# A change to a kernel

A Trainium2 kernel in raw Bass. Each change is traced through the code before it is run; then its result is given, and at the end why.

## The inputs

The reference program's inputs, by name, type and shape:

~~~text
L0_attn_x: float32 [1, 2048, 256]
L0_attn_W_qkv: float32 [256, 768]
L0_attn_W_o: float32 [256, 256]
L0_ffn_w_gate_up: float32 [2048, 256]
L0_ffn_w_proj: float32 [256, 1024]
L1_attn_Wq: float32 [256, 256]
L1_attn_bq: float32 [256]
L1_attn_Wk: float32 [256, 256]
L1_attn_bk: float32 [256]
L1_attn_Wv: float32 [256, 256]
L1_attn_bv: float32 [256]
L1_attn_Wo: float32 [256, 256]
L1_attn_bo: float32 [256]
L1_ffn_w_gate: float32 [256, 1024]
L1_ffn_w_up: float32 [256, 1024]
L1_ffn_w_down: float32 [1024, 256]
~~~

## The kernel

This version passes the check below. Parts that the changes do not touch are left out, as marked.

~~~python
from collections import namedtuple
from contextlib import ExitStack
import numpy as np
import concourse.bass as bass
from concourse import mybir
F32 = mybir.dt.float32
F32R = mybir.dt.float32r
BF16 = mybir.dt.bfloat16
ALU = mybir.AluOpType
ACT = mybir.ActivationFunctionType
AX = mybir.AxisListType
P = 128
# ... lines 13 to 15 left out
BLK = 512
NB = TOK // BLK
TPB = BLK // P
# ... lines 19 to 25 left out
HG = 4
NG = HEADS // HG
VW = 32
NPAIR = HEADS // 2
HALF = P // 2
# ... lines 31 to 36 left out
RMS_EPS = float(np.finfo(np.float32).eps)
NEG = -3.0e38
# ... lines 39 to 87 left out
def pe_transpose(e, g, s, n, bank):
    e.wait_ge(s.xn, n)
    for k in range(KD):
        for j in range(TPB):
            ins = e.transpose(g.ps[:, bank + k, j * P:(j + 1) * P], g.xn[:, j, k * P:(k + 1) * P], g.ident[:, :])
    ins.then_inc(s.tr, 1)
def act_hi(e, g, s, n, bank, xh=None):
    e.wait_ge(s.tr, n)
    for k in range(KD):
        e.activation((xh or g.xh)[:, k, :], g.ps[:, bank + k, :], ACT.Copy).then_inc(s.xhi, 1)
def dve_lo(e, g, s, n, bank, xh=None, xl=None):
    for k in range(KD):
        e.wait_ge(s.xhi, (n - 1) * KD + k + 1)
        e.tensor_tensor((xl or g.xl)[:, k, :], g.ps[:, bank + k, :], (xh or g.xh)[:, k, :].bitcast(F32),
                        ALU.subtract).then_inc(s.xlo, 1)
def setup_phase(nc, g, a):
    NW = KD * 2 * HID + NCH * D
    C = 512
    with ExitStack() as ctx:
# ... lines 107 to 120 left out
        def _(e):
# ... lines 122 to 130 left out
            e.dma_start(g.tri[:, :], a["tri"]).then_inc(s.xin, 16)
# ... lines 132 to 152 left out
        def _(e):
            e.wait_ge(s.cst, 17)
            for c in range(n):
# ... lines 156 to 158 left out
                e.matmul(g.ps[:, c % 4, :], ones[:, :], ab[:, c * C:(c + 1) * C],
# ... lines 160 to 163 left out
        def _(e):
            e.wait_ge(s.cst, 16)
            e.tensor_copy(g.identb[:, :], g.ident[:, :])
            e.tensor_copy(ones[:, :], g.cst[:, P + BLK:2 * P + BLK]).then_inc(s.cst, 1)
            for c in range(n // 2):
                cs = slice(c * W, (c + 1) * W)
                b = c % 2 * 2
                e.wait_ge(s.sums, 2 * c + 2)
                e.tensor_scalar(sc[:, cs].rearrange("p (b n) -> p b n", b=2), g.ps[:, b:b + 2, :], 1.0 / GROUP, 1e-8,
# ... lines 173 to 198 left out
def ffn_phase(nc, g, name, ternary, out=None, ahead=(), split=None):
# ... lines 200 to 207 left out
    with ExitStack() as ctx:
        s = named(g, nc, name, names)
        def sb(n, shape, dt):
            return ctx.enter_context(nc.sbuf_tensor(f"{name}_{n}", shape, dt))
# ... lines 212 to 232 left out
        xp, hp = [g.xh, g.xl], [hh, hl]
# ... lines 234 to 245 left out
        def _(e):
            def gate_up(b, c):
# ... lines 248 to 252 left out
                for half in range(2):
                    col = half * HID + c * P
                    for k in range(KD):
                        if c == 0 and half == 0 and not is_first(b):
                            e.wait_ge(s.xlo, b * KD - KD + k + 1)
                        for q, (w, x) in enumerate(terms):
                            ins = e.matmul(g.ps[:, slots[c] + half, :], w_up[w][:, k, col:col + P], xp[x][:, k, :],
                                           start=k == 0 and q == 0, stop=k == KD - 1 and q == len(terms) - 1)
                ins.then_inc(s.gu, 1)
            def down(b, u, tiles=range(TPB)):
# ... lines 263 to 265 left out
                for j in tiles:
                    todo = [(i, w, x) for i in range(GCH) for w, x in terms]
                    for q, (i, w, x) in enumerate(todo):
                        ins = e.matmul(g.ps[:, 6 + j // 2, (j % 2) * D:(j % 2 + 1) * D], hp[x][:, u, i, j * P:(j + 1) * P],
                                       w_dn[w][:, u * GCH + i, :], start=u == 0 and q == 0 and j % 2 == 0,
                                       stop=u == 1 and q == len(todo) - 1, skip_group_check=True)
                if j == TPB - 1:
                    ins.then_inc(s.dn if u else s.dnh, 1)
            def down_by_pair(b, u):
                e.wait_ge(s.mul, b * NCH + NCH)
                for i in range(GCH):
                    if i % 2 == 0:
                        e.wait_ge(s.hlo, (b * 2 + u) * PAIR + i // 2 + 1)
                    for j in range(TPB):
                        for q, (w, x) in enumerate(terms):
                            ins = e.matmul(g.ps[:, down_bank(b) + j // 2, (j % 2) * D:(j % 2 + 1) * D],
                                           hp[x][:, u, i, j * P:(j + 1) * P], w_dn[w][:, u * GCH + i, :],
                                           start=u == 0 and i == 0 and q == 0 and j % 2 == 0,
                                           stop=u == 1 and i == GCH - 1 and q == len(terms) - 1, skip_group_check=True)
                ins.then_inc(s.dn if u else s.dnh, 1)
            def squares(b, last):
                e.wait_ge(s.sqc, b * NCH + NCH)
                e.wait_ge(s.mul, last)
                for j in range(TPB):
                    for u in range(2):
                        ins = e.matmul(g.ps[:, TB, j:j + 1], ssq[:, u, j * P:(j + 1) * P], g.one_col[:, :],
                                       start=j == 0 and u == 0, stop=u == 1, skip_group_check=True)
# ... lines 293 to 321 left out
        def _(e):
            def silu(b, c):
# ... lines 324 to 327 left out
                e.activation(sil[:, c % 2, :], g.ps[:, slots[c], :], ACT.Silu).then_inc(s.silu, 1)
# ... lines 329 to 386 left out
        def _(e):
            def multiply(b, c):
# ... lines 389 to 392 left out
                e.tensor_tensor(h32[:, c // GCH, c % GCH, :], sil[:, c % 2, :], g.ps[:, slots[c] + 1, :],
# ... lines 394 to 398 left out
            def choose(b, u, step):
                un = b * 2 + u
                if step == 0:
                    e.wait_ge(s.abs, b * NCH + u * GCH + GCH)
                    if un:
                        e.wait_ge(s.rank, un)
                    e.tensor_tensor(win[:, 0:3, :], ab[:, u, 0:1, :].broadcast_to([P, 3, BLK]), ab[:, u, 1:4, :], ALU.is_ge)
                elif step == 1:
                    e.tensor_tensor(win[:, 3:5, :], ab[:, u, 1:2, :].broadcast_to([P, 2, BLK]), ab[:, u, 2:4, :], ALU.is_ge)
                    e.tensor_tensor(win[:, 5, :], ab[:, u, 2, :], ab[:, u, 3, :], ALU.is_ge).then_inc(s.cmp, 1)
                elif step == 2:
                    e.wait_ge(s.cmp, un + 1)
                    if un:
                        e.wait_ge(s.keep, un * GCH)
                    e.tensor_tensor(rank[:, 0:2, :], win[:, 0:4:3, :], win[:, 1:5:3, :], ALU.add)
                    e.tensor_tensor(rank[:, 2:4, :], win[:, 1:3, :], win[:, 3:5, :], ALU.add).then_inc(s.sum, 1)
                    e.wait_ge(s.sum, un + 1)
                    e.tensor_tensor(rank[:, 0:4:3, :], rank[:, 0:4:3, :], win[:, 2:6:3, :], ALU.add)
                    e.tensor_tensor(rank[:, 1:3, :], rank[:, 1:3, :], win[:, 0:6:5, :], ALU.subtract).then_inc(s.rank, 1)
                else:
                    e.wait_ge(s.rank, un + 1)
# ... lines 420 to 431 left out
            def mean_squares(b):
                e.wait_ge(s.sqs, b + 1)
                e.tensor_scalar(ms[:, :], g.ps[:, TB, 0:TPB], 4.0 / HID, 4.0 * RMS_EPS, ALU.mult, ALU.add).then_inc(s.ms, 1)
            def residual(b):
# ... lines 436 to 438 left out
                for j in range(TPB):
                    xt = g.x[:, ds(b * TPB + j, 1), :].rearrange("p a d -> p (a d)")
                    ins = e.scalar_tensor_tensor(out=xt, in0=g.ps[:, down_bank(b) + j // 2, (j % 2) * D:(j % 2 + 1) * D],
# ... lines 442 to 549 left out
def projections(nc, g, name, rope, a, sb, splits, small):
    NS = 6
# ... lines 552 to 562 left out
    own = sb("parts", [P, NS if rope else NS - 4, 2, BLK], F32R)
    low = slice(HALF // 2, HALF // 2 + 1)
    if rope:
        brow_raw = spare[0:HALF // 2 + 1, 6, :]
# ... lines 567 to 571 left out
    cp = [s.cp0, s.cp1, s.cp2, s.cp3, s.cp4, s.cp5]
# ... lines 573 to 576 left out
    def slot(b, m):
        return (b * NM + m) % NS
    def parts(b, m):
# ... lines 580 to 582 left out
        return own[:, q, :, :] if q < NS - 4 else spare[:, 2 * (q - NS + 4):2 * (q - NS + 5), :].bitcast(F32R)
    def stored(b, m):
        return 16 * ((b * NM + m) // NS + 1)
    def tensor(e, first_products):
        def body(b):
            for m in range(NM):
# ... lines 589 to 592 left out
                for swapped in range(2 if rope else 1):
                    col = swapped * 3 * D + m * P
                    bank = 2 + 2 * (m % 2) + swapped if rope else 2 + m
                    for k in range(KD):
                        if m == 0 and not swapped and not is_first(b):
                            e.wait_ge(s.xlo, b * KD - KD + k + 1)
                        for q, (w, x) in enumerate(terms):
                            ins = e.matmul(g.ps[:, bank, :], wq[w][:, k, col:col + P], xp[x][b % 2][:, k, :],
# ... lines 601 to 608 left out
            for j in range(TPB):
                dst = g.ps[:, 6 + j // 2, (j % 2) * D:(j % 2 + 1) * D]
# ... lines 611 to 625 left out
    def scalar(e):
        def body(b):
            for m in range(NM):
# ... lines 629 to 632 left out
                if b * NM + m >= NS:
                    e.wait_ge(cp[slot(b, m)], stored(b, m) - 16)
                e.activation(parts(b, m)[:, 0, :], z[:, m % 2, :] if rope else g.ps[:, 2 + m, :], ACT.Copy).then_inc(s.p0, 1)
                if m == 2 and not is_last(b):
                    act_hi(e, g, s, b + 1, 0, xh[(b + 1) % 2])
            for v in range(2):
                e.wait_ge(s.v, b * 2 + v + 1)
                e.activation(g.v[:, b * TPB + 2 * v:b * TPB + 2 * v + 2, :, 0:HD],
                             g.ps[:, 6 + v, :].rearrange("p (j h d) -> p j h d", j=2, d=HD), ACT.Copy).then_inc(s.vev, 1)
# ... lines 642 to 647 left out
    def vector(e, first_maxima):
        def rotate(b, m):
# ... lines 650 to 656 left out
            e.scalar_tensor_tensor(out=z[:, m % 2, :], in0=g.ps[:, slot, :], scalar=g.bqk[:, m:m + 1], in1=cs[:, b % 2, 0, :],
# ... lines 658 to 660 left out
            e.scalar_tensor_tensor(out=zb[:, m % 2, :], in0=g.ps[:, slot + 1, :], scalar=g.bqk[:, NM + m:NM + m + 1],
                                   in1=cs[:, b % 2, 1, :], op0=ALU.add, op1=ALU.mult).then_inc(s.za, 1)
        def remainder(b, m):
            e.wait_ge(s.p0, b * NM + m + 1)
            e.tensor_tensor(parts(b, m)[:, 1, :], z[:, m % 2, :] if rope else g.ps[:, 2 + m, :],
# ... lines 666 to 694 left out
        if rope:
            one = g.one_col[0:HALF // 2 + 1, :]
            e.tensor_copy(g.one_row[:, :], one.broadcast_to([HALF // 2 + 1, P]))
            e.tensor_scalar(g.brow[:, :], one.broadcast_to([HALF // 2 + 1, 2 * D]), 0.0, None, ALU.mult).then_inc(s.brow, 1)
# ... lines 699 to 707 left out
    def gpsimd(e):
        e.memset(g.v[:, :, :, HD:HD + 1], 1.0).then_inc(s.vinit, 1)
        def body(b):
            if not is_last(b):
                pool_rstd(e, g, s, b + 1)
            for m in range(NM if rope else 0):
                e.wait_ge(s.za, 2 * (b * NM + m + 1))
                e.tensor_tensor(z[:, m % 2, :], z[:, m % 2, :], zb[:, m % 2, :], ALU.add).then_inc(s.zc, 1)
        for b in range(NB):
            body(b)
    def load_k(e, b):
        for c in range(NM // 2, NM):
            e.wait_ge(cp[slot(b, c)], stored(b, c))
        for sec in range(SECS):
            src = a["qk_scratch"][K_PARTS[sec], 1, :, ds(b * BLK, BLK)].rearrange("(h r d) t -> r d h t", r=2, d=HD)
            for r in range(2):
                row = r * HALF + section(sec)
                e.dma_start(g.kt[row:row + HD, :, ds(b * BLK, BLK)].bitcast(F32), src[r]).then_inc(kl[b], 16)
    def sync(e, first_queries):
        def tables(b):
            for t in range(2):
                e.dma_start(cs[:, b % 2, t, :], a["rope"][t, :, ds(b * BLK, BLK)]).then_inc(tab[b % 2], 16)
        for dst, src in small:
            e.dma_start(dst, src).then_inc(s.sm, 16)
        if rope:
            e.wait_ge(s.wlo, len(pieces))
            tables(0)
        for r in range(2):
            e.dma_start(g.kt[r * HALF + XROW:r * HALF + XROW + g.bias_rows + MROWS, :, :].bitcast(F32),
                        a["kx"][8 - g.bias_rows:].rearrange("x (h r) t -> r x h t", r=2)[r]).then_inc(s.vtab, 16)
        for b in range(NB):
            if rope and b < NB - 1:
                if b:
                    e.wait_ge(s.za, 2 * NM * b)
                else:
                    e.wait_ge(s.brow, 4)
                tables(b + 1)
            for m in range(NM):
                e.wait_ge(s.r1, b * NM + m + 1)
                dst = a["qk_scratch"][:, m // 2, m % 2 * P:(m % 2 + 1) * P, b * BLK:(b + 1) * BLK]
                e.dma_start(dst.rearrange("a p t -> p a t"), parts(b, m).bitcast(F32)).then_inc(cp[slot(b, m)], 16)
                if b == 1 and m == 0:
                    load_k(e, 0)
                if b == 1 and m == 1:
                    first_queries(e, 0)
                if b == 2 and m == 0:
                    first_queries(e, 1)
        first_queries(e, 2)
    def queries_stored(e, b):
        for m in range(NM // 2):
            e.wait_ge(cp[slot(b, m)], stored(b, m))
    def parts_stored(e):
        for n in range(NM * NB - NS, NM * NB):
            e.wait_ge(cp[slot(n // NM, n % NM)], stored(n // NM, n % NM))
    def keys_loaded(e, b):
        if b == 0:
            e.wait_ge(s.vtab, 32)
        e.wait_ge(kl[b], 16 * 2 * SECS)
    def pairs_read(e):
        if rope:
            e.wait_ge(s.za, 2 * NM * NB)
        else:
            e.wait_ge(s.r1, NM * NB)
    def values_read(e):
        e.wait_ge(s.vev, 2 * NB)
        e.wait_ge(s.vinit, 1)
# ... lines 774 to 780 stand in the diff
            return c.enter_context(nc.sbuf_tensor(f"{name}_{n}", shape, dt))
        qt = sb("qt", [P, NPAIR, BLK], F32R)
        g.v = sb("v", [P, NT, HEADS, HD + 1], F32)
        mp = sb("maxima", [P, 2, HG, TPB, NB], F32)
        cneg = sb("cneg", [P, HG, TPB], F32)
        crem = sb("crem", [P, HG, TPB], F32)
        crow = sb("crow", [P, TPB, MROWS * HG], BF16)
        ctt = sb("ct", [MROWS * HG, BLK], F32R)
        with ExitStack() as before:
            kv = projections(nc, g, f"{name}_kv", rope, a, lambda n, shape, dt: sb(f"kv_{n}", shape, dt, before), splits, small)
        mrow = XROW + g.bias_rows
        PB = 3
        osb = sb("o", [P, BLK], F32)
        rinv = sb("rinv", [P, TPB, HG], F32)
        pr = sb("probs", [P, PB, HG, BLK], F32)
        SB, OB = 3, 7
        QLOAD = (2 * SECS + 2) * 16
        STEPS = [(qb, hg) for qb in range(NB) for hg in range(NG)]
        NS = len(STEPS)
        first = [0]
        mbase = [0]
        for qb, _ in STEPS:
            first.append(first[-1] + TPB * (qb + 1))
            mbase.append(mbase[-1] + HG // 2 * TPB * (qb + 1))
        UNITS = first[-1]
        LAG, LEAD = 3, 4
        PLACES = 2 * UNITS + LAG
        AHEAD = (0, 0, 1, 1, 1, 1, 2, 2)
        EARLY = mbase[1] + 2
        def where(unit):
            st = max(i for i in range(NS) if first[i] <= unit)
            return st, unit - first[st]
        def maxima_place(st):
            return max(0, 2 * (first[st] - LEAD))
        def row_place(st):
            return maxima_place(st) + 2
        def out_place(st):
            return 2 * first[st + 1] + LAG + 1
        def due(p):
            for st in range(NS):
                end = maxima_place(st)
                if p < end:
                    begin = maxima_place(st - 1)
                    return mbase[st] + -(-(mbase[st + 1] - mbase[st]) * (p - begin) // (end - begin))
            return mbase[NS]
        def max_item(k):
            st = max(i for i in range(NS) if mbase[i] <= k)
            qb = STEPS[st][0]
            p, rest = divmod(k - mbase[st], TPB * (qb + 1))
            t, c = divmod(rest, qb + 1)
            return st, qb, p, t, c, BLK if c < qb else (t + 1) * P
        def rows_of(h):
            return slice(h % 2 * HALF, h % 2 * HALF + g.krows)
        def key_tile(st, u):
            qb = STEPS[st][0]
            return (TPB * qb + u, u * P) if u < TPB else (u - TPB, 0)
        def pv_halves(off):
            w = BLK - off
            return [(off, off + w // 2), (off + w // 2, BLK)] if w > 2 * P else [(off, BLK), None]
        def slot_bank(r):
            return SB + 2 * (r % 2)
        def ahead(i):
            return range(sum(AHEAD[:i]), sum(AHEAD[:i + 1]))
        block = ctx.enter_context(nc.Block())
        @block.tensor
        def _(e):
            free = [None, None]
            ring = 0
            read = 0
            def open_slot():
                if free[ring % 2] is not None:
                    e.wait_ge(*free[ring % 2])
                elif ring:
                    kv.values_read(e)
                else:
                    kv.pairs_read(e)
                return slot_bank(ring)
            def close_slot(sem, value):
                nonlocal ring
                free[ring % 2] = (sem, value)
                ring += 1
            def max_products(k, bank=None):
                nonlocal read
                st, qb, p, t, c, w = max_item(k)
                hg = STEPS[st][1]
                if k == mbase[st]:
                    if qb == 0:
                        e.wait_ge((s.ql, s.qnext, s.qrest, s.qrest)[hg], QLOAD)
                    else:
                        e.wait_ge(s.ql, QLOAD * (NG * (qb - 1) + hg + 2))
                    if hg == 0:
                        kv.keys_loaded(e, qb)
                own = bank is None
                if own:
                    bank = open_slot()
                elif k:
                    e.wait_ge(s.mx, k)
                pair = hg * HG // 2 + p
                for x in range(2):
                    half = slice(x * HALF, (x + 1) * HALF)
                    for m in range(2 if c == qb else 0):
                        e.matmul(g.ps[:, bank + x, w - P:w], g.tri[half, (2 + m) * P:(3 + m) * P],
                                 g.tri[half, m * P:(m + 1) * P], start=m == 0, stop=False, skip_group_check=True)
                for x in range(2):
                    e.matmul(g.ps[:, bank + x, 0:w], qt[rows_of(x), pair, t * P:(t + 1) * P],
                             g.kt[rows_of(x), pair, c * BLK:c * BLK + w], start=c < qb, stop=True,
                             skip_group_check=c == qb).then_inc(s.amm, 1)
                read += 1
                if own:
                    close_slot(s.mx, read)
            def first_products(i):
                for k in ahead(i):
                    max_products(k, 0)
            def scores(un, half):
                st, u = where(un)
                kt, off = key_tile(st, u)
                hp = STEPS[st][1] * HG // 2 + half
                if u == 0 and half == 0:
# ... lines 899 to 922 stand in the diff
                    return
                lo, hi = cols
                for h in range(HG):
                    ins = e.matmul(g.ps[h * VW:h * VW + HD + 1, OB, lo:hi], g.v[:, kt, STEPS[st][1] * HG + h, :],
                                   pr[:, un % PB, h, lo:hi], start=u == 0 and half == 0, stop=u == tiles - 1,
                                   skip_group_check=True)
                if hi == BLK:
                    ins.then_inc(s.pv, 1)
            def maxima_rows(st):
                e.wait_ge(s.cfin, st + 1)
                psb = g.ps[:, open_slot(), :].bitcast(BF16)
                for t in range(TPB):
                    ins = e.transpose(psb[0:MROWS * HG, t * P:(t + 1) * P], crow[:, t, :], g.identb[:, :])
                ins.then_inc(s.ct, 1)
                close_slot(s.ctc, st + 1)
            def output(st):
                nonlocal read
                e.wait_ge(s.ose, st + 1)
                bank = open_slot()
                for t in range(TPB):
                    ins = e.transpose(g.ps[:, bank, t * P:(t + 1) * P], osb[:, t * P:(t + 1) * P], g.ident[:, :])
                ins.then_inc(s.ot, 1)
                read += 1
                close_slot(s.mx, read)
            kv.tensor(e, first_products)
            for k in range(mbase[1], EARLY):
                max_products(k)
            maxima_rows(0)
            for k in range(EARLY, due(0)):
                max_products(k)
            for p in range(PLACES):
                if p < 2 * UNITS:
                    scores(p // 2, p % 2)
                for k in range(due(p), due(p + 1)):
                    max_products(k)
                for st in range(1, NS):
                    if p == row_place(st):
                        maxima_rows(st)
                for st in range(NS - 1):
                    if p == out_place(st):
                        output(st)
                if p >= LAG:
                    values((p - LAG) // 2, (p - LAG) % 2)
            output(NS - 1)
        @block.vector
        def _(e):
            ring = 0
            read = 0
            def maxima(k, bank=None):
                nonlocal ring, read
                st, qb, p, t, c, w = max_item(k)
                if bank is None:
                    bank = slot_bank(ring)
                    ring += 1
                e.wait_ge(s.amm, 2 * k + 2)
                e.tensor_reduce(mp[:, st % 2, 2 * p:2 * p + 2, t, c], g.ps[:, bank:bank + 2, 0:w], AX.X, ALU.max).then_inc(s.mx, 1)
                read += 1
                if k + 1 == mbase[st + 1]:
                    finish_maxima(st)
            def finish_maxima(st):
                qb = STEPS[st][0]
                e.wait_ge(s.mx, read)
                if st:
                    e.wait_ge(s.cfin, st)
                e.tensor_reduce(cneg[:, :, :].rearrange("p h t -> p (h t)"),
                                mp[:, st % 2, :, :, 0:qb + 1].rearrange("p h t c -> p (h t) c"), AX.X, ALU.max,
                                negate=True).then_inc(s.cm, 1)
            def first_maxima(i):
                for k in ahead(i):
                    maxima(k, 0)
            def normalise(st):
                nonlocal ring, read
                if st == 0:
                    kv.parts_stored(e)
                e.wait_ge(s.ot, st + 1)
                if st == NS - 1:
                    e.wait_ge(s.mx, read)
                po = g.ps[:, slot_bank(ring), :].rearrange("p (t h w) -> p t h w", t=TPB, h=HG)
                e.reciprocal(rinv[:, :, :], po[:, :, :, HD]).then_inc(s.ri, 1)
                e.wait_ge(s.ri, st + 1)
                yv = g.y[:, st * TPB:(st + 1) * TPB, :].rearrange("p t (h d) -> p t h d", h=HG)
                e.tensor_tensor(yv, po[:, :, :, 0:HD], rinv[:, :, :].unsqueeze(3).broadcast_to([P, TPB, HG, HD]),
                                ALU.mult).then_inc(s.mx, 1)
                ring += 1
                read += 1
            kv.vector(e, first_maxima)
            for k in range(mbase[1], EARLY):
                maxima(k)
            ring += 1
            for k in range(EARLY, due(0)):
                maxima(k)
            for p in range(PLACES):
                for k in range(due(p), due(p + 1)):
                    maxima(k)
                for st in range(1, NS):
                    if p == row_place(st):
                        ring += 1
                for st in range(NS - 1):
                    if p == out_place(st):
                        normalise(st)
            normalise(NS - 1)
            e.wait_ge(s.mx, read)
        @block.gpsimd
        def _(e):
# ... lines 1027 to 1033 stand in the diff
                e.tensor_copy(cr[:, 0], whole).then_inc(s.cp, 1)
                e.wait_ge(s.cp, 3 * st + 1)
                e.tensor_tensor(rest, whole, cr[:, 0], ALU.subtract).then_inc(s.cp, 1)
                e.wait_ge(s.cp, 3 * st + 2)
# ... lines 1038 to 1043 stand in the diff
            ring = EARLY - mbase[1]
            def rows(st, bank):
                e.wait_ge(s.ct, st + 1)
                if st:
                    e.wait_ge(s.cdma, 32 * st)
                psb = g.ps[:, bank, :].bitcast(BF16)
                e.activation(ctt[:, :], psb[0:MROWS * HG, 0:BLK], ACT.Copy).then_inc(s.ctc, 1)
            def exps(un, half):
                st, u = where(un)
                off = key_tile(st, u)[1]
                for x in range(2):
                    h = 2 * half + x
                    i = 4 * un + h
                    e.wait_ge(s.st, i + 1)
                    if h == 0 and un >= PB:
                        e.wait_ge(s.pv, un - PB + 1)
                    e.activation(pr[:, un % PB, h, off:BLK], g.ps[:, i % SB, off:BLK], ACT.Exp,
                                 scale=HD ** -0.5).then_inc(s.ex, 1)
            def copy_out(st):
                e.wait_ge(s.pv, first[st + 1])
                if st:
                    e.wait_ge(s.ot, st)
                e.activation(osb[:, :], g.ps[:, OB, :], ACT.Copy).then_inc(s.ose, 1)
            rows(0, slot_bank(ring))
            ring = due(0) - mbase[1] + 1
            for p in range(PLACES):
                if p < 2 * UNITS:
                    exps(p // 2, p % 2)
                ring += due(p + 1) - due(p)
                for st in range(1, NS):
                    if p == row_place(st):
                        rows(st, slot_bank(ring))
                        ring += 1
                for st in range(NS - 1):
                    if p == out_place(st):
                        ring += 1
                    if p == 2 * first[st + 1] + LAG - 1:
                        copy_out(st)
            copy_out(NS - 1)
        @block.sync
        def _(e):
            def load_q(qb, hg, n, loaded):
                pairs, toks = slice(hg // 2, (hg + n) // 2), slice(qb * BLK, (qb + 1) * BLK)
                for sec in range(SECS):
                    src = a["qk_scratch"][Q_PARTS[sec], 0, hg * HD:(hg + n) * HD, toks].rearrange("(h r d) t -> r d h t", r=2, d=HD)
                    for r in range(2):
                        row = r * HALF + sec * HD + (sec == 2) * (g.bias_rows + MROWS)
                        e.dma_start(qt[row:row + HD, pairs, :].bitcast(F32), src[r]).then_inc(loaded, 16)
                for r in range(2):
                    e.dma_start(qt[r * HALF + XROW:r * HALF + mrow + MROWS, pairs, :].bitcast(F32),
                                qx[:, hg:hg + n, toks].rearrange("x (h r) t -> r x h t", r=2)[r]).then_inc(loaded, 16)
            def rows(st):
                hg = STEPS[st][1]
                e.wait_ge(s.ctc, st + 1)
                for r in range(2):
                    e.dma_start(qt[r * HALF + mrow:r * HALF + mrow + MROWS, hg * HG // 2:(hg + 1) * HG // 2, :].bitcast(F32),
                                ctt[r * MROWS * HG // 2:(r + 1) * MROWS * HG // 2, :].bitcast(F32)).then_inc(s.cdma, 16)
            def first_queries(e, part):
                if part == 0:
                    kv.queries_stored(e, 0)
                    load_q(0, 0, HG, s.ql)
                elif part == 1:
                    load_q(0, HG, HG, s.qnext)
                else:
                    load_q(0, 2 * HG, HEADS - 2 * HG, s.qrest)
            kv.sync(e, first_queries)
            rows(0)
            for st in range(NS):
                qb, hg = STEPS[st]
                if st < NS - 1:
                    rows(st + 1)
                if st < NB - 1:
                    kv.load_k(e, st + 1)
                if qb < NB - 1:
                    e.wait_ge(s.st, 4 * first[st + 1])
                    e.wait_ge(s.ql, QLOAD * (st + 1))
                    if st == 1:
                        e.wait_ge(s.qnext, QLOAD)
                    if st == 2:
                        e.wait_ge(s.qrest, QLOAD)
                    kv.queries_stored(e, qb + 1)
                    load_q(qb + 1, hg * HG, HG, s.ql)
            e.wait_ge(s.cdma, 32 * NS)
def project_phase(nc, g, name, bias, loads=()):
    with ExitStack() as ctx:
        s = named(g, nc, name, "tr xhi xlo o res" + (" w0 w1 whi wlo" if loads else ""))
        ln = named(g, nc, name + "_ln", LN_SEMS)
        def sb(n, shape, dt):
            return ctx.enter_context(nc.sbuf_tensor(f"{name}_{n}", shape, dt))
# ... lines 1133 to 1137 left out
        cuts = [(i, slice(c, c + C)) for i, (raw, _, _) in enumerate(splits) for c in range(0, raw.shape[1], C)]
        block = ctx.enter_context(nc.Block())
        @block.tensor
        def _(e):
            yv = g.y[:, :, :].rearrange("p (b a t) c -> p b a t c", b=NB, a=NG)
            def transposes(b):
                if b >= 2:
                    e.wait_ge(s.xlo, (b - 1) * KD)
                for a in range(NG):
                    k, r = a // (NG // KD), a % (NG // KD) * HG * HD
                    for j in range(TPB):
                        ins = e.matmul(g.ps[r:r + HG * HD, 2 * (b % 2) + k, j * P:(j + 1) * P], yv[:, b, a, j, :],
                                       g.ident[:, :], start=True, stop=True)
                ins.then_inc(s.tr, 1)
            def project(b):
                e.wait_ge(s.xlo, b * KD + KD)
                for j in range(TPB):
# ... lines 1155 to 1157 left out
                    for q, (k, w, x) in enumerate(todo):
                        ins = e.matmul(g.ps[:, 4 + j, 0:D], yp[x][:, b % 2, k, j * P:(j + 1) * P], wo[w][:, k, :],
                                       start=q == 0, stop=not bias and q == len(todo) - 1)
                    if bias:
                        ins = e.matmul(g.ps[:, 4 + j, 0:D], g.one_row[:, :], g.brow[:, D:2 * D], start=False, stop=True)
# ... lines 1163 to 1171 left out
        def _(e):
            def weight_hi(q):
                i, cut = cuts[q]
                raw, hi, _ = splits[i]
                e.activation(hi[:, cut], raw[:, cut], ACT.Copy).then_inc(s.whi, 1)
            for b in range(NB):
# ... lines 1178 to 1180 left out
                for k in range(KD):
                    e.activation(yh[:, b % 2, k, :], g.ps[:, 2 * (b % 2) + k, :], ACT.Copy).then_inc(s.xhi, 1)
                if loads and b >= 2:
                    e.wait_ge(s.w0, 16)
                    for q in range(2 * b - 4, 2 * b - 2):
                        weight_hi(q)
                if b == NB - 1:
                    act_hi(e, g, ln, 1, 0)
                    if loads:
                        e.wait_ge(s.w1, 16)
                        for q in (4, 5):
                            weight_hi(q)
        @block.gpsimd
        def _(e):
            pool_rstd(e, g, ln, 1)
        @block.vector
        def _(e):
            def low_parts(b):
                for k in range(KD):
                    e.wait_ge(s.xhi, b * KD + k + 1)
                    e.tensor_tensor(yl[:, b % 2, k, :], g.ps[:, 2 * (b % 2) + k, :], yh[:, b % 2, k, :].bitcast(F32),
                                    ALU.subtract).then_inc(s.xlo, 1)
            def weight_lo(q):
                i, cut = cuts[q]
                raw, hi, lo = splits[i]
                e.wait_ge(s.whi, q + 1)
                e.tensor_tensor(lo[:, cut], raw[:, cut], hi[:, cut].bitcast(F32), ALU.subtract).then_inc(s.wlo, 1)
            low_parts(0)
            for b in range(NB):
                if b < NB - 1:
                    low_parts(b + 1)
                else:
                    if loads:
                        weight_lo(0)
                        weight_lo(1)
                    dve_lo(e, g, ln, 1, 0)
                    if loads:
                        weight_lo(2)
                        weight_lo(3)
                for j in range(TPB):
                    e.wait_ge(s.o, b * TPB + j + 1)
                    xt = g.x[:, b * TPB + j, :]
                    e.tensor_tensor(xt, g.ps[:, 4 + j, 0:D], xt, ALU.add).then_inc(s.res, 1)
                if b == 0:
                    e.wait_ge(s.res, TPB)
                    dve_stats(e, g, ln, 1, 0)
                if b == 1:
                    dve_normalise(e, g, ln, 1, 0)
            if loads:
                weight_lo(4)
                weight_lo(5)
                e.wait_ge(s.wlo, len(cuts))
            e.wait_ge(s.res, NB * TPB)
        @block.sync
        def _(e):
            for i, sem in enumerate([s.w0, s.w1] if loads else []):
                fetch(e, sem, loads[i:i + 1])
            if loads:
                e.wait_ge(s.w0, 16)
                e.wait_ge(s.w1, 16)
def build(nc, a, out):
    with ExitStack() as ctx:
        def sb(n, shape, dt, c=ctx):
            return c.enter_context(nc.sbuf_tensor(n, shape, dt))
        g = Shared()
        g.sems = []
        g.ps = ctx.enter_context(nc.psum_tensor("psum", [P, 8, 512], F32))
        g.x = sb("x_resident", [P, NT, D], F32)
        g.xh, g.xl, g.xn = sb("xh", [P, KD, BLK], F32R), sb("xl", [P, KD, BLK], F32R), sb("xn", [P, TPB, D], F32)
        g.cst = sb("consts", [P, 2 * P + BLK], F32)
        g.tri = sb("tri", [P, 4 * P], BF16)
        g.ident = g.cst[:, 0:P]
        g.identb = sb("identb", [P, P], BF16)
        g.mhalf, g.one_col, g.one_row = sb("mhalf", [P, TPB], F32), sb("one_col", [P, 1], F32), sb("one_row", [HALF // 2 + 1, P], F32R)
        g.stats, g.mv = sb("stats", [P, TPB, 6], F32), sb("mv", [P, TPB, 2], F32)
        g.var, g.rstd, g.fence = sb("var", [P, TPB], F32), sb("rstd", [P, TPB], F32), sb("fence", [P, 4], F32)
        g.y = sb("y", [P, NB * NG * TPB, HG * HD], F32)
        raw = g.y[:, :, :].rearrange("p a c -> p (a c)")
        def kmajor(ap):
            return ap.rearrange("(k p) n -> p k n", p=P)
        def attention_loads(rope):
            n = KD * (5 if rope else 3) * D
            names = ("w_qkv1", "w_o1") if rope else ("w_qkv", "w_o")
            return [(kmajor(a[names[0]]), (KD, n // KD), raw[:, 0:n]), (kmajor(a[names[1]]), (KD, D), raw[:, n:n + KD * D])]
        def attention(name, rope, c):
            g.bias_rows = 0 if rope else 8
            g.krows = SECS * HD + g.bias_rows + MROWS
            n = KD * (5 if rope else 3) * D
            g.wo_h, g.wo_l = sb(f"{name}_wo_h", [P, KD * D], F32R, c), sb(f"{name}_wo_l", [P, KD * D], F32R, c)
            if rope:
                g.bqk, g.brow = sb("bqk", [P, 8], F32, c), sb("brow", [HALF // 2 + 1, 2 * D], F32R, c)
            with ExitStack() as c2:
                g.kt = sb(f"{name}_kt", [P, NPAIR, TOK], F32R, c2)
                attention_phase(nc, g, f"{name}_att", rope, a, a["qx_rope"] if rope else a["qx_alibi"],
                                [raw[:, 0:n], raw[:, n:n + KD * D]],
                                [(g.bqk[:, :], a["b_qk"])] if rope else [])
        def ffn_weights(c, tag):
            g.wgu_h, g.wgu_l = sb(f"wgu_h{tag}", [P, KD * 2 * HID], F32R, c), sb(f"wgu_l{tag}", [P, KD * 2 * HID], F32R, c)
            g.wdn_h, g.wdn_l = sb(f"wdn_h{tag}", [P, NCH * D], F32R, c), sb(f"wdn_l{tag}", [P, NCH * D], F32R, c)
        gate_up_load = (kmajor(a["w_gu1"]), (KD, 2 * HID), raw)
        down_load = (kmajor(a["w_dn1"]), (NCH, D))
        with ExitStack() as c:
            g.wt = sb("w_ternary", [P, KD * 2 * HID + NCH * D], F32R, c)
            setup_phase(nc, g, a)
            ffn_phase(nc, g, "ffn0a", True, ahead=attention_loads(False))
            attention("l0", False, c)
            project_phase(nc, g, "l0_out", False)
            with ExitStack() as c2:
                ffn_weights(c2, 1)
                with ExitStack() as c3:
                    raw_down = sb("raw_down1", [P, NCH * D], F32, c3)
                    ffn_phase(nc, g, "ffn0b", True, ahead=[gate_up_load, down_load + (raw_down[:, :],)],
                              split=[(raw, g.wgu_h, g.wgu_l), (raw_down[:, :], g.wdn_h, g.wdn_l)])
                recycle(nc, g)
                ffn_phase(nc, g, "ffn1a", False, ahead=attention_loads(True))
        with ExitStack() as c:
            attention("l1", True, c)
            ffn_weights(c, 2)
            with ExitStack() as c2:
                raw_up, raw_down = sb("raw_up2", [P, KD * 2 * HID], F32, c2), sb("raw_down2", [P, NCH * D], F32, c2)
                project_phase(nc, g, "l1_out", True, [gate_up_load[:2] + (raw_up[:, :],), down_load + (raw_down[:, :],)])
            ffn_phase(nc, g, "ffn1b", False, out)
def shape_constants():
    f32 = np.float32
    bf = np.dtype("bfloat16")
    ident = np.eye(P, dtype=f32)
    q, k = np.arange(P)[:, None], np.arange(P)[None, :]
    mask = np.zeros((P, BLK), f32)
    mask[:, BLK - P:] = np.where(k > q, f32(NEG), f32(0))
    groups = (q // GROUP == k // GROUP).astype(f32)
    consts = np.concatenate([ident, mask, groups], axis=1)
    later = np.where(q > k, f32(NEG), f32(0)).astype(f32)
    tri = np.concatenate([np.concatenate([m[c * HALF:(c + 1) * HALF]] * 2, axis=0) for m in (ident, later) for c in range(2)], axis=1)
    slope = (f32(4) * f32(2) ** (f32(-8) / np.arange(1, HEADS + 1, dtype=f32))).astype(f32)
    high = (slope.view(np.uint32) & np.uint32(0xFFFFF000)).view(f32)
    pos = np.arange(TOK)
    places = (pos // P * P).astype(f32), (pos % P).astype(f32)
    kx = np.zeros((8 + MROWS, HEADS, TOK), f32)
    qx = np.zeros((8 + MROWS, HEADS, TOK), f32)
    kx[8:] = 1
    for n, p in enumerate([high, slope - high]):
        for m, place in enumerate(places):
            r = 4 * n + 2 * m
            kx[r], qx[r] = place, p[:, None]
            kx[r + 1], qx[r + 1] = p[:, None], -place
    theta = np.power(f32(10000.0), np.repeat(-np.arange(0, HD, 2, dtype=f32) / f32(HD), 2)).astype(f32)
    angle = (np.arange(TOK, dtype=f32)[:, None] * theta[None, :]).astype(f32)
    sign = np.where(np.arange(HD) % 2 == 0, f32(-1), f32(1))
    rope = np.stack([np.tile(np.cos(angle).T, (P // HD, 1)), np.tile((np.sin(angle) * sign).T, (P // HD, 1))])
    return {"consts": consts, "tri": tri.astype(bf), "in_kx": kx, "in_qx_alibi": qx,
            "in_qx_rope": np.zeros((MROWS, HEADS, TOK), f32), "rope": rope.astype(f32)}
def kernel(**inputs):
    import numpy as _np
    import concourse.bacc as _bacc
    from concourse import mybir as _mybir
    from concourse.bass_utils import run_bass_kernel_spmd as _run
    i = {n: _np.asarray(v) for n, v in inputs.items()}
    def members(w):
        return w.reshape(2, P, 4, -1).transpose(0, 2, 1, 3).reshape(HID, -1)
    arrays = shape_constants()
    arrays["x"] = i["L0_attn_x"].reshape(TOK, D)
    arrays["w_gu"] = i["L0_ffn_w_gate_up"].T
    arrays["w_pj"] = i["L0_ffn_w_proj"].T
    arrays["w_qkv"] = i["L0_attn_W_qkv"]
    arrays["w_o"] = i["L0_attn_W_o"]
    arrays["w_gu1"] = _np.concatenate([members(i["L1_ffn_w_gate"].T), members(i["L1_ffn_w_up"].T)], axis=0).T
    arrays["w_dn1"] = members(i["L1_ffn_w_down"])
    swap = _np.arange(D) ^ 1
    arrays["w_qkv1"] = _np.concatenate([i["L1_attn_Wq"], i["L1_attn_Wk"], i["L1_attn_Wv"],
                                        i["L1_attn_Wq"][swap], i["L1_attn_Wk"][swap]], axis=0).T
    arrays["w_o1"] = i["L1_attn_Wo"].T
    arrays["b_qk"] = _np.concatenate([i["L1_attn_bq"], i["L1_attn_bk"], i["L1_attn_bq"][swap],
                                      i["L1_attn_bk"][swap]]).reshape(8, P).T
    arrays["b_row"] = _np.concatenate([i["L1_attn_bv"], i["L1_attn_bo"]]).reshape(1, 2 * D)
    arrays = {n: _np.ascontiguousarray(v) for n, v in arrays.items()}
    nc = _bacc.Bacc("TRN2", target_bir_lowering=False, num_devices=1)
    a = {n: nc.dram_tensor(f"in_{n}", v.shape, _mybir.dt.from_np(v.dtype), kind="ExternalInput").ap() for n, v in arrays.items()}
    a["qk_scratch"] = nc.dram_tensor("qk_scratch", (2, 2, D, TOK), F32, kind="Internal").ap()
    for n in ("kx", "qx_alibi", "qx_rope"):
        a[n] = nc.dram_tensor(n, arrays[f"in_{n}"].shape, F32, kind="Internal").ap()
    out = nc.dram_tensor("out_x", (TOK, D), _mybir.dt.float32, kind="ExternalOutput").ap()
    build(nc, a, out)
    r = _run(nc, [{f"in_{n}": v for n, v in arrays.items()}], core_ids=[0])
    return r.results[0]["out_x"].reshape(1, TOK, D)
~~~

## The check

Each version is built for the chip and then run in the instruction-level simulator with its race detector on. The run must end, and the outputs must be finite and agree with the reference within bounds. A version can fail by a data race, a semaphore race, a deadlock, NaN or inf, wrong values, a read of memory that it has not written, or a refusal by the build. The simulator fills memory that was never written with NaN and refuses most reads of bytes that still belong to an earlier tile.

## Change 1, to the kernel above

~~~diff
--- before.py
+++ after.py
@@ -774,7 +774,7 @@
     return Projections(tensor, scalar, vector, gpsimd, sync, load_k, queries_stored, parts_stored, keys_loaded,
                        pairs_read, values_read)
 def attention_phase(nc, g, name, rope, a, qx, splits, small):
-    names = "ql qnext qrest amm mx cfin cm cp ct ctc cdma st ex pv ose ot ri"
+    names = "ql qnext qrest amm mx cfin cm cp ct ctc cdma st ex cut pv ose ot ri"
     with ExitStack() as ctx:
         s = named(g, nc, name, names)
         def sb(n, shape, dt, c=ctx):
@@ -899,24 +899,22 @@
                     e.wait_ge(s.cdma, 32 * (st + 1))
                 for x in range(2):
                     i = 4 * un + 2 * half + x
-                    rows = slice(x * HALF, (x + 1) * HALF)
                     if i >= SB:
                         e.wait_ge(s.ex, i - SB + 1)
                     elif i < 2:
                         e.wait_ge(s.mx, mbase[1])
-                    for c in range(2 if u < TPB else 0):
-                        e.matmul(g.ps[:, i % SB, off:off + P], g.tri[rows, c * P:(c + 1) * P],
-                                 g.tri[rows, (2 + c) * P:(3 + c) * P], start=c == 0, stop=False, skip_group_check=True)
                     e.matmul(g.ps[:, i % SB, off:BLK], g.kt[rows_of(x), hp, kt * P:(kt + 1) * P],
-                             qt[rows_of(x), hp, off:BLK], start=u >= TPB, stop=True,
-                             skip_group_check=u < TPB).then_inc(s.st, 1)
+                             qt[rows_of(x), hp, off:BLK], start=True, stop=True).then_inc(s.st, 1)
             def values(un, half):
                 st, u = where(un)
                 kt, off = key_tile(st, u)
                 tiles = first[st + 1] - first[st]
                 cols = pv_halves(off)[half]
                 if half == 0:
-                    e.wait_ge(s.ex, 4 * un + 4)
+                    if u < TPB:
+                        e.wait_ge(s.cut, 2 * (st * TPB + u) + 2)
+                    else:
+                        e.wait_ge(s.ex, 4 * un + 4)
                     if u == 0 and st:
                         e.wait_ge(s.ose, st)
                 if cols is None:
@@ -1027,7 +1025,7 @@
             kv.gpsimd(e)
             cr = crow[:, :, :].rearrange("p t (r a h) -> p a h r t", r=2, a=MROWS)
             whole, rest = [t[:, :, :].rearrange("p (h r) t -> p h r t", r=2) for t in (cneg, crem)]
-            for st in range(NS):
+            def split_maxima(st):
                 e.wait_ge(s.cm, st + 1)
                 if st:
                     e.wait_ge(s.ct, st)
@@ -1038,6 +1036,19 @@
                 e.tensor_copy(cr[:, 1], rest).then_inc(s.cp, 1)
                 e.wait_ge(s.cp, 3 * st + 3)
                 e.tensor_tensor(cr[:, 2], rest, cr[:, 1], ALU.subtract).then_inc(s.cfin, 1)
+            def cut(un, half):
+                off = key_tile(*where(un))[1]
+                e.wait_ge(s.ex, 4 * un + 2 * half + 2)
+                tile = pr[:, un % PB, 2 * half:2 * half + 2, off:off + P]
+                e.affine_select(tile, tile, [[0, 2], [1, P]], ALU.is_ge, 0.0, base=0, channel_multiplier=-1).then_inc(s.cut, 1)
+            for st in range(2):
+                split_maxima(st)
+            for p in range(2 * UNITS):
+                if where(p // 2)[1] < TPB:
+                    cut(p // 2, p % 2)
+                for st in range(2, NS):
+                    if p == maxima_place(st):
+                        split_maxima(st)
         @block.scalar
         def _(e):
             kv.scalar(e)
~~~

### Trace

1. The hunks in order.
   - `names` gains the semaphore `cut`.
   - `scores` loses `rows` and the two mask matmuls from `g.tri`. The remaining product becomes `start=True, stop=True` on bank `i % SB`.
   - `values` waits on `s.cut` for `u < TPB`, otherwise on `s.ex` as before.
   - On gpsimd the loop over `st` becomes `split_maxima(st)`.
   - `cut` is added: an in-place `affine_select` on `pr`. It is followed by a loop that interleaves cuts with splits for `st >= 2`.

2. Constants. `(s.ql, s.qnext, s.qrest, s.qrest)[hg]` gives NG = 4, so HEADS = 16. `m // 2, m % 2 * P` spans a D of 256, so HD = 16. The exp scale `HD ** -0.5` is therefore 0.25. `first` begins 0, 4, 8, 12, 16 for query block 0, then grows by 8 per step in block 1.

3. The name. `s.cut` comes from `named(g, nc, name, names)`, like its neighbours, and only the Pool cut increments it. The local function `cut` does not shadow `s.cut`. The allocation body is left out.

4. Does the select keep the right triangle? The score product has `g.kt[..., kt * P:(kt + 1) * P]` as stationary operand, so partitions are keys and columns are queries. For `u < TPB`, `off = u * P`, and column `off + j` meets key `off + p`. Pattern `[[0, 2], [1, P]]` with multiplier -1 gives j - p, kept where >= 0. Future keys (p > j) become 0.0, the triangle that `later` marked with NEG. The tile is [128, 2, 128] and the pattern counts are 2 and 128. The operand is fp32 in SBUF, which Pool can reach.

5. Is the bank state sound without the mask? For u = 1, `start=True` writes columns 128 to 512 and the exp reads `off:BLK`, the same columns. Nothing accumulates across units in banks 0 to 2. The waits `s.ex, i - SB + 1` and `s.mx, mbase[1]` remain, so nothing is lost with the removed matmuls.

6. Do the cut counts match? Diagonal units come first in each step, two cuts each. Unit 0 waits for 2, unit 3 for 8. Step 1, u = 0 (unit 4) waits for 2 * 4 + 2 = 10, the tenth cut. Step 4 starts at unit 16 and waits for 34, after 32 cuts from four steps; its units 20 to 23 are off-diagonal and wait on `s.ex`. In the last step, st = 15, u = 3 waits for 2 * 63 + 2 = 128, the total of 16 * 4 * 2. The counts agree.

7. Are the `pr` accesses ordered? `cut(un, 0)` waits for ex 4un + 2, so heads 0 and 1 have landed; half 1 waits for 4un + 4. PE waits for both cuts, which carries the exps of all four heads to PE through Pool. ACT reuses a slot only after `s.pv, un - PB + 1`, and that pv follows the cuts of the old unit. No access to `pr` is left unordered. Consecutive Pool cuts touch different heads, and each core reads its own partitions in place, so the Trainium skill's warning about reading another core's fresh write does not bite.

8. Can Pool block the chain? `maxima_place(0)` and `maxima_place(1)` are both 0, so `due(0)` is `mbase[2]`, and steps 0 and 1 finish their maxima before place 0. `split_maxima(1)` needs ct 1, from `maxima_rows(0)`, which PE issues before that. For st = 2, Pool splits at p = 8 after `cut(4, 0)`, which needs ex 18 from place 8. Its cm 3 comes from vector work through place 7, and ct 2 from row place 2. PE asks for cfin 3 at row place 10. In the middle, st = 5 has first[5] = 24 and a split at p = 40, while PE needs it at 42. The last, st = 15, has the same gap of two places. `values` at place 2un + 3 needs the cut of place 2un + 1; any split before it needs only earlier maxima and transposes. No cycle.

9. Are the exps still bounded before the cut? The old mask put -3.0e38 under every future key before `ACT.Exp`. Now `e.activation(pr[:, un % PB, h, off:BLK], g.ps[...], ACT.Exp, scale=HD ** -0.5)` sees raw future scores. The subtracted maximum still comes from `max_products`, whose `g.tri` mask leaves future keys out, so it does not bound them.

10. How large can they be in layer 0? `kx[r], qx[r] = place, p[:, None]` and `kx[r + 1], qx[r + 1] = p[:, None], -place` add slope * (key - query), positive for future keys. `slope` is 4 * 2^(-8/n). For n = 16 that is 2.828, and times 0.25 gives 0.7071 per position. In a diagonal tile the largest distance is 127, which gives 89.8; distance 126 gives 89.1, for two pairs. The fp32 exp overflows just above 88.72.

11. Does the data part cancel it? The exponent is 89.8 plus the difference between the future key's product and the row maximum, both scaled. With small products, 89.8 stays above 88.72. With differences of order one, some pair among 16 diagonal tiles, each with three pairs at distance 126 or more, very probably exceeds it. Head 15 reaches 0.691 * 127 = 87.7 and can join. Input magnitudes are not printed, so this is very likely rather than certain. The Trainium skill gives +Inf as exp's result for +Inf, and its fp32 range has no finite value for exp(89.8), so `pr` is expected to receive inf.

12. Does the inf reach the output? The select replaces p > j by 0.0 rather than multiplying, so `values` would read 0.0 and the output would stay finite. The layer 1 rope tables add no growing bias, so the effect is confined to layer 0. The inf exists in `pr` between exp and cut, which is inf on the way. Whether the check stops on a written intermediate is the uncertain point.

13. Weighing. Masking geometry, counts, ordering and progress all close. The one fault is the unmasked exp of head 16 at the far corner of a diagonal tile, met at the first unit of its head group. The forecast is inf on the way; if the check looked only at outputs, the version would pass, since the select discards those values.

Verdict before the run: it produces NaN or inf (chance of passing: 34 in 100).

### Result

The version produced NaN or inf.

~~~text
NonfiniteError: dt.float32@psum_set:[[4096, 128], [1, 512]]_acted has 2 nonfinite elements, 0.0030517578125%
~~~

## Trying a fix

Steps 9 to 11 found it: the 2 nonfinite elements of the `_acted` tile, width 512, fit the exp of raw future scores near 89.8. A repair can lower the whole exponent; a constant subtracted from each query's row term cancels in `normalise`.

~~~diff
--- before.py
+++ after.py
@@ -986,4 +986,6 @@
                                 mp[:, st % 2, :, :, 0:qb + 1].rearrange("p h t c -> p (h t) c"), AX.X, ALU.max,
                                 negate=True).then_inc(s.cm, 1)
+                e.wait_ge(s.cm, 2 * st + 1)
+                e.tensor_scalar(cneg[:, :, :], cneg[:, :, :], 64.0, None, ALU.subtract).then_inc(s.cm, 1)
             def first_maxima(i):
                 for k in ahead(i):
@@ -1027,5 +1029,5 @@
             whole, rest = [t[:, :, :].rearrange("p (h r) t -> p h r t", r=2) for t in (cneg, crem)]
             def split_maxima(st):
-                e.wait_ge(s.cm, st + 1)
+                e.wait_ge(s.cm, 2 * st + 2)
                 if st:
                     e.wait_ge(s.ct, st)
~~~

The 64 becomes 16 after the scale 0.25, so 89.8 falls to about 73.8, some 15 below overflow. Numerator and ones column share the factor exp(-16), and a row maximum gives 1e-7, far from underflow. `cm` now rises by two per step and Pool waits for both; `cfin` still guards reuse of `cneg`. Risks are slightly coarser score rounding in layer 1 and a fault in the cuts that the early stop hid. Both look smaller than the gain. Chance of passing: 86 in 100.

The patched version passed the check.

The run passed, so the lower exponents stay finite on the check's inputs, and the Pool cuts met no race, deadlock or wrong values there. The patched version was not run on a chip. The patch cures the overflow and keeps the whole change, for one more Vector operation and wait per step. Lowering the whole exponent is one repair, not the only one: the `g.tri` products before the change lowered only the exponents of future keys. The room of some 15 is not a bound for every input. The shift also applies in layer 1, where no alibi term grows; no run tested whether it is needed there.

## Why change 1 failed

The deciding rule comes from the message: a non-finite activation result fails, even when a later select would discard it. Before the change the `g.tri` products put NEG (−3.0e38) under every future key inside PSUM, so `ACT.Exp` never read a raw future score. The row maximum alone gave no such protection.

On a chip the select would likely replace the inf with 0.0 before `values` reads it. This was not run.

The trace in hindsight. Steps 9 and 10 decided it, and both hold. The recount agrees: head 15 gives 0.691 × 127 = 87.76, which step 11 cut to 87.7; 128 cuts; waits 10, 34 and 128; splits at places 8 and 40. Step 2 inferred HEADS and HD from printed indices, since their defining lines are left out. Step 11's "very probably" was a guess about input size; the failed run bears it out. Step 12's doubt, whether a written intermediate stops the check, is settled too: for this activation's result it does. The patched version keeps the cuts and their waits and passed, so on these inputs the geometry, ordering and progress argued in steps 4 and 6 to 8 are now borne out by a run, with `cm` counted by two per step.

To carry over. When a causal mask moves from before an exponential to after it, bound the largest exponent of a future key, position bias included, against fp32's limit near 88.72, because the row maximum was taken over the allowed keys only.
